# Group-normalised S5 state-space block with gated projection and residual

A Trainium2 kernel in raw Bass, and a series of changes to it. Each change is traced through the code, then its result is given.

The kernel handles 16 batches of 96 channels by 256 positions in two halves `H` of eight batches, each held as four tiles of 512 columns. Group statistics are combined, and centring is done, by matmuls on PE. The first layer norm feeds a diagonal state recurrence: `scan` runs inside blocks of eight steps on the vector engine, and `seed_sum`, `doubling` and `doubled` carry the state `Z` between blocks. The outputs then pass through a Gelu, a second layer norm, a gated projection and a residual sum. The eight PSUM banks are reused from stage to stage, and all ordering among the sync, scalar, vector, tensor and Pool engines comes from explicit semaphore increments and `wait_ge` thresholds.

## The inputs

The reference program's inputs, by name, type and shape:

~~~text
x: float32 [16, 96, 16, 16]
L0_conv_ln1_g: float32 [96]
L0_conv_ln1_b: float32 [96]
L0_conv_Lambda: float32 [48, 2]
L0_conv_Bmat: float32 [48, 96, 2]
L0_conv_Cmat: float32 [96, 48, 2]
L0_conv_D: float32 [96]
L0_conv_log_step: float32 [48]
L0_conv_ln2_g: float32 [96]
L0_conv_ln2_b: float32 [96]
L0_conv_W_enc: float32 [192, 96]
L0_conv_W_dec: float32 [96, 96]
~~~

## The kernel

This version passes the check below. Parts that the changes do not touch are left out, as marked.

~~~python
from contextlib import ExitStack
import concourse.bass as bass
from concourse import mybir
import numpy as np
ALU = mybir.AluOpType
ACT = mybir.ActivationFunctionType
F32 = mybir.dt.float32
BF16 = mybir.dt.bfloat16
I32 = mybir.dt.int32
B, C, L = 16, 96, 256
P2 = 96
T = 8
NA = L // T
HB = B // 2
HC = HB * L
RC = HB * NA
TILE = 512
NT = HC // TILE
RT = TILE // RC
CH = 128
NCH = HC // CH
QROW = 8
QSTRIP = 32
LOADS = ((0, 2), (2, 4), (4, 8), (8, 12), (12, 16))
WARM = (12, 1, 4, 2, 2)
WARM_N = 256
GROUP = 3
NGRP = GROUP * L
FIRST_PM = 2
GN_EPS = 1e-5
LN_EPS = 1e-5
POWERS = list(range(T + 1)) + [2 * T, 4 * T, 8 * T, 16 * T]
NK = len(POWERS)
K16 = POWERS.index(2 * T)
NX = 6
NDBL = 4
TWO_PI_HI = 6.28125
TWO_PI_MID = 0.0019340515136718750
TWO_PI_LO = 2 * np.pi - TWO_PI_HI - TWO_PI_MID
PI_BELOW = 3.1415925
ROUND = 1.5 * 2.0 ** 23
RSQRT_SEED = float(0x5F1FFFF9)
RSQRT_SCALE = 64.0 / 9.0
(LR, LI, LS, RHO, NRHO, G1, B1, DD, G2, B2, KV) = range(11)
NS = KV + NK
(M_NM, M_GD, M_GV, M_P, M_ID, M_SW, M_B, M_BS, M_C, M_CS, M_B1, M_WD, M_WE) = [96 * i for i in range(13)]
M_Z = M_WE + 192
ZW = QROW - 1 + QSTRIP
NM = M_Z + ZW
N_EARLY = M_SW
def s5_block(nc, x, small, mats, mask_in, out):
    ctx = ExitStack()
    with ctx:
        def sb(name, shape, dt=F32):
            return ctx.enter_context(nc.sbuf_tensor(name, shape, dt))
        def sem(name):
            return ctx.enter_context(nc.semaphore(name))
# ... lines 58 to 66 left out
        Z = sb("Z", [P2, 2, HB, NA])
# ... lines 68 to 73 left out
        bst = sb("bst", [96, C + 1])
        bt1 = sb("bt1", [96, C])
        um = sb("um", [C + 1, T, 96])
        yl = sb("yl", [96, 2, T, 96])
        dm = sb("dm", [96, 96])
        wm = sb("wm", [96, WARM_N])
        pm = sb("pm", [96, B, 96])
        bcm = sb("bcm", [128, NCH, 96], BF16)
        cmask = sb("cmask", [128, NCH + 2])
        vecs = sb("vecs", [96, 3])
        db = sb("db", [96, 1])
        tb = sb("tb", [96, 20, NK])
        sc = sb("sc", [96, 21])
# ... lines 87 to 93 left out
        ps = ctx.enter_context(nc.psum_tensor("ps", [128, 8, TILE], F32))
# ... lines 95 to 104 left out
        umat_done = sem("umat_done")
        um_ready = sem("um_ready")
        rotx_ready = sem("rotx_ready")
        yl_ready = sem("yl_ready")
        dm_ready = sem("dm_ready")
        db_ready = sem("db_ready")
        angle_unit_ready = sem("angle_unit_ready")
        cos_ready = sem("cos_ready")
        decay_ready = sem("decay_ready")
        pm_act = sem("pm_act")
        bcm_ready = sem("bcm_ready")
        vecs_done = sem("vecs_done")
        vecs_ready = sem("vecs_ready")
# ... lines 118 to 136 left out
        w_first = sem("w_first")
        w_local = [sem("w_local_a"), sem("w_local_b")]
        z_sum = sem("z_sum")
        z_seed = sem("z_seed")
        z_ready = sem("z_ready")
        y_done = sem("y_done")
        gl_ready = sem("gl_ready")
        y2_pool = sem("y2_pool")
        y2_vec = sem("y2_vec")
        enc_done = sem("enc_done")
        gz_ready = sem("gz_ready")
        zz_ready = sem("zz_ready")
        dec_done = sem("dec_done")
# ... lines 150 to 152 left out
        def bank(H, i):
            return ps[:, 4 * H + i, :]
        def cols(t, H, i, p=96):
            return t[0:p, H, TILE * i:TILE * (i + 1)]
        def rcols(t, H, b, p=96):
            return t[0:p, H, RC * b:RC * (b + 1)]
        def pair(t, j):
            return t.rearrange("c (b x) -> c b x", b=RT)[:, :, CH // RT * j:CH // RT * (j + 1)]
        def s(c, n=1):
            return sm[:, c:c + n]
        def m(c, n=96):
            return mt[:, c:c + n]
# ... lines 165 to 167 left out
        def tbl(k, n=NK, at=0):
            return tb[:, k, at:at + n]
        def scol(k):
            return sc[:, k:k + 1]
# ... lines 172 to 174 left out
        ZD = {(0, 0): (0, 0), (0, 1): (0, 2), (0, 2): (0, 1), (0, 3): (0, 3)} | {(1, i): (1, i) for i in range(NT)}
        block = ctx.enter_context(nc.Block())
        @block.sync
        def _(sp):
            for k, (first, last) in enumerate(LOADS):
                if last == B:
                    sp.dma_start(mt[:, N_EARLY:], mats[:, N_EARLY:]).then_inc(in_mats, 16)
                sp.dma_start(xs[:, first:last, :], x[:, first:last, :]).then_inc(in_x[k], 16)
                if last == HB:
                    sp.dma_start(mt[:, 0:N_EARLY], mats[:, 0:N_EARLY]).then_inc(in_early, 16)
            for n in range(2 * NT):
                H, i = divmod(n, NT)
                sp.wait_ge(out_ready, n + 1)
                sp.dma_start(out[:, 2 * n:2 * n + 2, :],
                             cols(ost, H, i).rearrange("c (n l) -> c n l", l=L)).then_inc(stored, 16)
            sp.wait_ge(stored, 16 * 2 * NT)
        @block.gpsimd
        def _(pool):
            n = [0]
            def chain(ins):
                n[0] += 1
                ins.then_inc(pool_chain, 1)
            def settle():
                pool.wait_ge(pool_chain, n[0])
            nc.gpsimd.memset(fx[96:97, :, :], 1.0).then_inc(ones_ready, 1)
            nc.gpsimd.memset(Z[:, :, :, 0:1], 0.0).then_inc(ones_ready, 1)
            def tt(o, a, b, op):
                chain(nc.gpsimd.tensor_tensor(o, a, b, op))
            def ts(o, a, s1, s2, op0, op1=None):
                if s2 is None:
                    chain(nc.gpsimd.tensor_scalar(o, a, s1, None, op0))
                else:
                    chain(nc.gpsimd.tensor_scalar(o, a, s1, s2, op0, op1))
            pool.wait_ge(in_small, 16)
            nc.gpsimd.tensor_tensor(db[:, :], s(DD), s(B1), ALU.mult).then_inc(db_ready, 1)
            pool.wait_ge(in_early, 16)
            nc.gpsimd.tensor_scalar(dm[:, :], m(M_ID), s(DD), None, ALU.mult).then_inc(dm_ready, 1)
            pool.wait_ge(angle_unit_ready, 1)
            ts(tbl(ANG), s(KV, NK), scol(TH), None, ALU.mult)
            settle()
# ... lines 215 to 223 left out
            nc.gpsimd.tensor_scalar(tbl(RED), tbl(ANG), PI_BELOW, -PI_BELOW, ALU.min,
                                    ALU.max).then_inc(angles_ready, 1)
            tt(scol(ABSI), scol(ABSI), scol(STEP), ALU.mult)
            settle()
            ts(scol(MASK), scol(ABSI), float(np.float32(2 * np.pi)) / 4, 2.0, ALU.is_lt, ALU.mult)
            pool.wait_ge(sines_ready, 2)
            tt(tbl(SH2), tbl(SH), tbl(SH), ALU.mult)
            settle()
            ts(tbl(CM1), tbl(SH2), -2.0, None, ALU.mult)
            settle()
            nc.gpsimd.tensor_scalar(tbl(COS), tbl(CM1), 1.0, None, ALU.add).then_inc(cos_ready, 1)
            nc.gpsimd.tensor_scalar(tbl(NSS), tbl(SIN), s(RHO), None, ALU.mult).then_inc(cos_ready, 1)
            pool.wait_ge(cos_ready, 2)
            tt(scol(MR), scol(MASK), s(NRHO), ALU.mult)
            ts(scol(MI), scol(MASK), -1.0, None, ALU.mult)
# ... lines 239 to 241 left out
            ts(tbl(SU), tbl(SIN), scol(MI), None, ALU.mult)
            pool.wait_ge(decay_ready, 1)
            for dst, unit in ((XCO, COS), (XSI, SSG)):
                ts(tbl(dst, 1, 0), tbl(unit, 1, T), tbl(RK, 1, 1), tbl(RK, 1, 0), ALU.mult, ALU.mult)
                ts(tbl(dst, 1, 1), tbl(unit, 1, K16), tbl(RK, 1, 1), tbl(RK, 1, T), ALU.mult, ALU.mult)
                tt(tbl(dst, 4, 2), tbl(unit, 4, K16), tbl(RK, 4, K16), ALU.mult)
            settle()
            pool.wait_ge(in_mats, 16)
            pool.wait_ge(pm_ready, FIRST_PM + HB)
            def combine(dst, mat_a, ca, mat_b, cb, n_mats):
                def mat(c):
                    return m(c).unsqueeze(1).broadcast_to([96, n_mats, 96])
                def coef(c):
                    return c.unsqueeze(2).broadcast_to([96, n_mats, 96])
                chain(nc.gpsimd.tensor_tensor(dst[:, 0], mat(mat_a), coef(ca), ALU.mult))
                chain(nc.gpsimd.tensor_tensor(dst[:, 1], mat(mat_b), coef(cb), ALU.mult))
                settle()
                return nc.gpsimd.tensor_tensor(dst[:, 0], dst[:, 0], dst[:, 1], ALU.add)
            def second_input(H):
                yv = y2[:, H, :].rearrange("c (m b) -> c b m", b=T)
                for i in (0, 2):
                    pool.wait_ge(gl_ready, NT * H + i + 1)
                    nc.gpsimd.tensor_tensor(
                        yv[:, RT * i:RT * (i + 1), :], cols(gl, H, i).rearrange("c (b m) -> c b m", b=RT),
                        cols(fx, H, i).rearrange("c (b m) -> c b m", b=RT), ALU.add).then_inc(y2_pool, 1)
            def residual(H):
                for i in range(NT):
                    pool.wait_ge(fy_ready, NT * H + i + 1)
                    nc.gpsimd.tensor_tensor(
                        cols(res, H, i), cols(fy, H, i),
                        xs[:, HB * H + 2 * i:HB * H + 2 * i + 2, :].rearrange("c n l -> c (n l)"),
                        ALU.add).then_inc(res_ready, 1)
            combine(yl, M_C, tbl(CU, T), M_CS, tbl(SU, T), T).then_inc(yl_ready, 1)
            combine(rotX, M_ID, tbl(XCO, NX), M_SW, tbl(XSI, NX), NX).then_inc(rotx_ready, 1)
            pool.wait_ge(yl_ready, 1)
            nc.gpsimd.tensor_tensor(yl[:, 1], yl[:, 0], tbl(RK, T).unsqueeze(2).broadcast_to([96, T, 96]),
                                    ALU.mult).then_inc(yl_ready, 1)
            for H in range(2):
                second_input(H)
                if H:
                    residual(0)
            residual(1)
        @block.scalar
        def _(act):
            act.dma_start(sm[:, :], small).then_inc(in_small, 16)
            act.dma_start(cmask[:, :], mask_in).then_inc(in_mask, 16)
            act.wait_ge(in_mask, 16)
            nc.scalar.activation(bcm[:, :, :], cmask[:, 0:NCH].unsqueeze(2).broadcast_to([128, NCH, 96]),
                                 ACT.Copy).then_inc(bcm_ready, 1)
            def sines():
                act.wait_ge(angles_ready, 1)
                nc.scalar.activation(tbl(SIN), tbl(RED), ACT.Sin).then_inc(sines_ready, 1)
                nc.scalar.activation(tbl(SH), tbl(RED), ACT.Sin, scale=0.5).then_inc(sines_ready, 1)
            def scale_centering(n):
                act.wait_ge(gn_shift, 1)
                nc.scalar.activation(pm[:, n, :], m(M_P), ACT.Copy,
                                     scale=gn[:, 0, G_SCALE, n:n + 1]).then_inc(pm_act, 1)
            def rotations():
                act.wait_ge(in_mats, 16)
                act.wait_ge(cos_ready, 2)
                for b in range(T):
                    nc.scalar.activation(rotC[:, b, :], m(M_ID), ACT.Copy, scale=tbl(COS, 1, b)).then_inc(rot_ready, 1)
            def group_bias(H):
                act.wait_ge(bias_done, H + 1)
                nc.scalar.activation(gn[:, H, G_BIAS, 0:HB], bank(1, 2 * H + 1)[0:96, 2 * HB:3 * HB],
                                     ACT.Copy).then_inc(bias_ready, 1)
            def evacuate_batch(H, n, t, func, ready):
                act.wait_ge(centered[0], HB * H + 2 * (n // 2) + 2)
                if n == 0:
                    act.wait_ge(bias_ready, H + 1)
                nc.scalar.activation(
                    t[:, H, :].rearrange("c (b n a) -> c n b a", b=T, n=HB)[:, n],
                    bank(H, n // 2)[0:96, L * (n % 2):L * (n % 2 + 1)].rearrange("c (a b) -> c b a", b=T),
                    func, bias=gn[:, H, G_BIAS, n:n + 1]).then_inc(ready, 1)
            def centered_values(H, first, last):
                for n in range(first, last):
                    evacuate_batch(H, n, xc, ACT.Identity, taken[0])
            def squares(H, first, last):
                for n in range(first, last):
                    evacuate_batch(H, n, sq, ACT.Square, squared[0])
            def evacuate(H):
                act.wait_ge(vecs_ready, 1)
                for i in range(NT):
                    act.wait_ge(centered[1], NT * H + i + 1)
                    nc.scalar.activation(cols(sq, H, i), bank(H, i)[0:96, :], ACT.Square,
                                         bias=vecs[:, 2:3]).then_inc(squared[1], 1)
                    nc.scalar.activation(cols(xc, H, i), bank(H, i)[0:96, :], ACT.Identity,
                                         bias=vecs[:, 2:3]).then_inc(taken[1], 1)
            def first_state(H):
                act.wait_ge(u_done, NT * H + 1)
                nc.scalar.activation(rcols(w, H, 0), bank(H, 0)[0:96, 0:RC], ACT.Copy).then_inc(w_first, 1)
            def seed(H):
                act.wait_ge(z_sum, (1 + NDBL) * H + 1)
                nc.scalar.activation(
                    Z[:, H, :, 1:], bank(H, NT - 1)[0:96, 0:RC].rearrange("p (n a) -> p n a", a=NA)[:, :, 1:],
                    ACT.Copy).then_inc(z_seed, 1)
            def gelu_y(H):
                act.wait_ge(db_ready, 1)
                for i in range(NT):
                    act.wait_ge(y_done, NT * H + i + 1)
                    nc.scalar.activation(cols(gl, H, i), bank(H, i)[0:96, :], ACT.Gelu,
                                         bias=db[:, 0:1]).then_inc(gl_ready, 1)
            def gelu_z(H, i):
                act.wait_ge(enc_done, NT * H + i + 1)
                nc.scalar.activation(cols(gz, H, i), bank(*Z2[H, i])[0:96, :], ACT.Gelu,
                                     bias=vecs[:, 1:2]).then_inc(gz_ready, 1)
            for n in range(FIRST_PM, HB):
                scale_centering(n)
            sines()
            group_bias(0)
            squares(0, 0, 2)
            centered_values(0, 0, 2)
            squares(0, 2, HB)
            centered_values(0, 2, HB)
            act.wait_ge(vecs_done, 1)
            nc.scalar.activation(vecs[:, :], bank(1, 1)[0:96, 0:3], ACT.Copy).then_inc(vecs_ready, 1)
            rotations()
            group_bias(1)
            squares(1, 0, 2)
            centered_values(1, 0, 2)
            squares(1, 2, 4)
            act.wait_ge(umat_done, 1)
            nc.scalar.activation(um[:, 0:5, :], bank(0, 2)[0:97, 0:480].rearrange("c (b j) -> c b j", j=96),
                                 ACT.Copy).then_inc(um_ready, 1)
            nc.scalar.activation(um[:, 5:8, :], bank(0, 3)[0:97, 0:288].rearrange("c (b j) -> c b j", j=96),
                                 ACT.Copy).then_inc(um_ready, 1)
            squares(1, 4, HB)
            centered_values(1, 2, HB)
            act.wait_ge(ones_ready, 2)
            first_state(0)
            seed(0)
            first_state(1)
            gelu_y(0)
            seed(1)
            evacuate(0)
            gelu_y(1)
            gelu_z(0, 0)
            evacuate(1)
            for i in range(1, NT):
# ... lines 381 to 384 left out
        def _(pe):
            def mm(o, lhsT, rhs, start=True, stop=True):
                return nc.tensor.matmul(o, lhsT, rhs, start=start, stop=stop)
            def group_mean(H):
                pe.wait_ge(gn_stats, HB * (H + 1))
                mm(bank(1, 2 * H)[0:96, 0:2 * HB].rearrange("c (n e) -> c n e", e=2), m(M_NM),
                   st[:, HB * H:HB * (H + 1), 1:5:3]).then_inc(gn_mean, 1)
            def group_variance(H):
                var = bank(1, 2 * H + 1)[0:96, 0:2 * HB].rearrange("c (n e) -> c n e", e=2)
                mm(var, m(M_GV), st[:, HB * H:HB * (H + 1), 2:6:3], stop=False)
                pe.wait_ge(gn_dev, H + 1)
                mm(var, m(M_GD), gdev[:, H], start=False).then_inc(gn_var, 1)
            def group_bias(H):
                pe.wait_ge(gn_shift, H + 1)
                mm(bank(1, 2 * H + 1)[0:96, 2 * HB:3 * HB], m(M_P), gn[:, H, G_SHIFT, 0:HB]).then_inc(bias_done, 1)
            def warm_up(count, free):
                for _ in range(count):
                    mm(free[0:96, 0:WARM_N], wm[:, 0:96], wm[:, :])
            def center_batch(H, n):
                if H:
                    pe.wait_ge(pm_ready, FIRST_PM + n + 1)
                elif n < FIRST_PM:
                    pe.wait_ge(pm_ready, n + 1)
                else:
                    pe.wait_ge(pm_act, n - FIRST_PM + 1)
                mm(bank(H, n // 2)[0:96, L * (n % 2):L * (n % 2 + 1)], pm[:, HB * H + n, :],
                   xs[:, HB * H + n, :]).then_inc(centered[0], 1)
            def center(H, i):
                mm(bank(H, i)[0:96, :], m(M_P), cols(y2, H, i)).then_inc(centered[1], 1)
            def variances(k, H, i):
                if i == 0:
                    pe.wait_ge(taken[k], NT * H + 1 if k else HB * H + 2)
                pe.wait_ge(squared[k], NT * H + i + 1 if k else HB * H + 2 * (i + 1))
                for g in range(NT):
                    tokens = cols(sq, H, i)[:, CH * g:CH * (g + 1)] if k else pair(cols(sq, H, g), i)
                    strip = bank(H, 0)[QSTRIP * g:QSTRIP * (g + 1), 0:CH]
                    last = mm(strip if k else strip.rearrange("c (b x) -> c b x", b=RT),
                              m(M_Z + QROW - 1 - i, QSTRIP), tokens, start=(i == 0), stop=(i == NT - 1))
                if i == NT - 1:
                    last.then_inc(variance[k], 1)
            def broadcast(k, H, between=None):
                pe.wait_ge(inv_ready[k], H + 1)
                for i in range(NT):
                    if k == 0:
                        pe.wait_ge(taken[0], HB * H + 2 * (i + 1))
                        if H == 0 and i == 2:
                            between()
                        if H == 0 and i >= 2:
                            pe.wait_ge(um_ready, i - 1)
                    else:
                        pe.wait_ge(taken[1], NT * H + i + 1)
                    for j in range(NT):
                        if k == 0:
                            last = mm(pair(bank(H, i)[0:96, :], j), bcm[:, NT * j + i, :],
                                      parts[:, H, :].rearrange("c (b x) -> c b x", b=RT))
                        else:
                            last = mm(bank(H, i)[0:96, CH * j:CH * (j + 1)], bcm[:, NT * i + j, :], parts[:, H, :])
                    last.then_inc(inv_bcast[k], 1)
            def inputs(H, i):
                pe.wait_ge(fx_ready, NT * H + i + 1)
                for j in range(RT):
                    b = RT * i + j
                    last = mm(bank(H, i)[0:96, RC * j:RC * (j + 1)], um[:, b, :], rcols(fx, H, b, 97))
                last.then_inc(u_done, 1)
            def seed_sum(H):
                pe.wait_ge(w_local[H], T - 1)
                pe.wait_ge(rotx_ready, 1)
                w7 = rcols(w, H, T - 1).rearrange("p (n a) -> p n a", a=NA)
                o = bank(H, NT - 1)[0:96, 0:RC].rearrange("p (n a) -> p n a", a=NA)
                mm(o[:, :, 1:], rotX[:, 0, 0, :], w7[:, :, 0:NA - 1], stop=False)
                mm(o[:, :, 2:], rotX[:, 0, 1, :], w7[:, :, 0:NA - 2], start=False).then_inc(z_sum, 1)
            def doubling(H, k):
                d = 2 ** (k + 1)
                pe.wait_ge(z_seed, H + 1)
                if k:
                    pe.wait_ge(z_ready, NDBL * H + k)
                o = bank(H, NT - 1)[0:96, 0:RC].rearrange("p (n a) -> p n a", a=NA)
                mm(o[:, :, d:], rotX[:, 0, 2 + k, :], Z[:, H, :, 0:NA - d]).then_inc(z_sum, 1)
            def direct(H, i):
                if i < NT - 1:
                    pe.wait_ge(w_local[H], RT * (i + 1) - 1)
                else:
                    pe.wait_ge(z_ready, NDBL * (H + 1))
                mm(bank(H, i)[0:96, :], dm[:, :], cols(fx, H, i), stop=False)
            def local_outputs(H, i):
                for j in range(RT):
                    b = RT * i + j
                    if b:
                        pe.wait_ge(w_local[H], b)
                    mm(bank(H, i)[0:96, RC * j:RC * (j + 1)], yl[:, 0, b, :], rcols(w, H, b),
                       start=False, stop=False)
            def carried_outputs(H, i):
                pe.wait_ge(z_ready, NDBL * (H + 1))
                for j in range(RT):
                    last = mm(bank(H, i)[0:96, RC * j:RC * (j + 1)], yl[:, 1, RT * i + j, :],
                              Z[:, H].rearrange("p n a -> p (n a)"), start=False, stop=(j == RT - 1))
                last.then_inc(y_done, 1)
            def encode(H, i):
                if H == 0:
                    pe.wait_ge(fy_ready, (2, 4, 4, 4)[i])
                    if i == 2:
                        pe.wait_ge(taken[1], NT + 3)
                    if i == 3:
                        pe.wait_ge(taken[1], 2 * NT)
                        pe.wait_ge(var_read, 4)
                else:
                    pe.wait_ge(fy_ready, NT + i + 1)
                    pe.wait_ge(out_ready, (1, 2, 3, 4)[i])
                mm(bank(*Z1[H, i])[0:96, :], m(M_WE), cols(fy, H, i))
                mm(bank(*Z2[H, i])[0:96, :], m(M_WE + 96), cols(fy, H, i)).then_inc(enc_done, 1)
            def decode(H, i):
                pe.wait_ge(zz_ready, NT * H + i + 1)
                mm(bank(*ZD[H, i])[0:96, :], m(M_WD), cols(zz, H, i)).then_inc(dec_done, 1)
            pe.wait_ge(wm_ready, 1)
            warm_up(WARM[0], bank(0, 3))
            pe.wait_ge(in_early, 16)
            group_mean(0)
            warm_up(WARM[1], bank(0, 3))
            group_variance(0)
            warm_up(WARM[2], bank(0, 3))
            center_batch(0, 0)
            center_batch(0, 1)
            group_bias(0)
            for n in range(2, HB):
                if n == 5:
                    group_mean(1)
                center_batch(0, n)
            group_variance(1)
            warm_up(WARM[3], bank(1, 0))
            pe.wait_ge(in_mats, 16)
            for i in range(NT):
                variances(0, 0, i)
            mm(bank(1, 1)[0:96, 0:1], m(M_WE), s(B2))
            mm(bank(1, 1)[0:96, 1:2], m(M_WE + 96), s(B2))
            mm(bank(1, 1)[0:96, 2:3], m(M_P), s(B1)).then_inc(vecs_done, 1)
            center_batch(1, 0)
            group_bias(1)
            center_batch(1, 1)
            pe.wait_ge(vecs_ready, 1)
            center_batch(1, 2)
            center_batch(1, 3)
            warm_up(WARM[4], bank(1, 2))
            pe.wait_ge(taken[0], HB)
            pe.wait_ge(bst_ready, 1)
            pe.wait_ge(rot_ready, T + 1)
            for part, first, last in ((2, 0, 5), (3, 5, 8)):
                o = bank(0, part)[0:97, 0:96 * (last - first)]
                mm(o, bst[:, :], rotS[:, first:last, :], stop=False)
# ... lines 533 to 540 left out
            variances(0, 1, 1)
            pe.wait_ge(ones_ready, 1)
            for i in range(NT):
                if i < 2:
                    variances(0, 1, i + 2)
                inputs(0, i)
            pe.wait_ge(dm_ready, 1)
            pe.wait_ge(yl_ready, 1)
            for i in range(NT - 1):
                direct(0, i)
                local_outputs(0, i)
            seed_sum(0)
            broadcast(0, 1)
            for i in range(NT):
                inputs(1, i)
                doubling(0, i)
            direct(0, NT - 1)
            local_outputs(0, NT - 1)
            pe.wait_ge(yl_ready, 2)
            for i in range(NT):
                carried_outputs(0, i)
            seed_sum(1)
            for i in range(NT - 1):
                direct(1, i)
                local_outputs(1, i)
            pe.wait_ge(y2_pool, 2)
            pe.wait_ge(y2_vec, 2)
            for i in range(NT):
                center(0, i)
                doubling(1, i)
            for i in range(NT):
                variances(1, 0, i)
# ... lines 573 to 593 left out
            encode(1, 1)
            encode(1, 2)
            decode(1, 0)
            encode(1, 3)
            decode(1, 1)
            decode(1, 2)
            decode(1, 3)
        @block.vector
        def _(dve):
            def stt(o, a, sca, b, op0, op1):
                return nc.vector.scalar_tensor_tensor(out=o, in0=a, scalar=sca, in1=b, op0=op0, op1=op1)
            def scaled(o, a, s1, s2, op0, op1=None):
                if s2 is None:
                    return nc.vector.tensor_scalar(o, a, s1, None, op0)
                return nc.vector.tensor_scalar(o, a, s1, s2, op0, op1)
            class Steps:
                def __init__(self, done):
                    self.done, self.count = done, 0
                def add(self, ins):
                    self.count += 1
                    ins.then_inc(self.done, 1)
                def settle(self):
                    dve.wait_ge(self.done, self.count)
                def next_stt(self, *a):
                    self.settle()
                    self.add(stt(*a))
                def next_ts(self, *a):
                    self.settle()
                    self.add(scaled(*a))
                def next_tt(self, *a):
                    self.settle()
                    self.add(nc.vector.tensor_tensor(*a))
            norm, par = Steps(norm_steps), Steps(par_steps)
            def statistics(H, q):
                for k, (first, _) in enumerate(LOADS):
                    if first == HB * H + q:
                        dve.wait_ge(in_x[k], 16)
                nc.vector.bn_stats(st[:, HB * H + q, :], xs[:, HB * H + q, :]).then_inc(gn_stats, 1)
            def inverse_root(y, v, t, u, between=lambda j: None):
                norm.next_ts(y.bitcast(I32), v.bitcast(I32), -0.5, RSQRT_SEED, ALU.mult, ALU.add)
                between(0)
# ... lines 635 to 670 left out
            def scale_centering(H, n):
                nc.vector.tensor_scalar(pm[:, HB * H + n, :], m(M_P), gn[:, H, G_SCALE, n:n + 1], None,
                                        ALU.mult).then_inc(pm_ready, 1)
            def inverse_sigma(k, H, between=lambda j: None):
                y, v, t, u = [rs[:, H, j, :] for j in range(4)]
                dve.wait_ge(variance[k], H + 1)
                scaled(v, bank(H, 0)[:, 0:CH], RSQRT_SCALE / C, RSQRT_SCALE * LN_EPS,
                       ALU.mult, ALU.add).then_inc(var_read, 1)
                dve.wait_ge(var_read, 2 * k + H + 1)
                between(-1)
                inverse_root(y, v, t, u, between)
                between(7)
                norm.next_ts(upper[:, H, :], y, 1.0, None, ALU.mult)
                between(8)
                dve.wait_ge(in_mask, 16)
                norm.next_stt(t, upper[:, H, :], cmask[:, NCH:NCH + 1], y, ALU.mult, ALU.add)
                between(9)
                norm.next_ts(upper[:, H, :], t, 1.0, None, ALU.mult)
                between(10)
                norm.settle()
                stt(parts[:, H, :], upper[:, H, :], cmask[:, NCH + 1:NCH + 2], t,
                    ALU.mult, ALU.add).then_inc(inv_ready[k], 1)
                between(11)
            def scale_tile(k, H, i, dst, gain, ready):
                dve.wait_ge(inv_bcast[k], NT * H + i + 1)
                stt(cols(dst, H, i), cols(xc, H, i), gain, bank(H, i)[0:96, :],
                    ALU.mult, ALU.mult).then_inc(ready, 1)
            def scan(H, b):
                dve.wait_ge(u_done, NT * H + b // RT + 1)
                if b == 1:
                    dve.wait_ge(w_first, H + 1)
                else:
                    dve.wait_ge(w_local[H], b - 1)
                stt(rcols(w, H, b), rcols(w, H, b - 1), tbl(RK, 1, 1),
                    bank(H, b // RT)[0:96, RC * (b % RT):RC * (b % RT + 1)],
                    ALU.mult, ALU.add).then_inc(w_local[H], 1)
            def doubled(H, k):
                d = 2 ** (k + 1)
                dve.wait_ge(z_sum, (1 + NDBL) * H + k + 2)
                o = bank(H, NT - 1)[0:96, 0:RC].rearrange("p (n a) -> p n a", a=NA)
                zd = Z[:, H, :, d:]
                nc.vector.tensor_tensor(zd, zd, o[:, :, d:], ALU.add).then_inc(z_ready, 1)
            def gate(H, i):
                dve.wait_ge(gz_ready, NT * H + i + 1)
                stt(cols(zz, H, i), bank(*Z1[H, i])[0:96, :], vecs[:, 0:1], cols(gz, H, i),
                    ALU.add, ALU.mult).then_inc(zz_ready, 1)
            def finish(H, i):
                dve.wait_ge(dec_done, NT * H + i + 1)
                dve.wait_ge(res_ready, NT * H + i + 1)
                stt(cols(ost, H, i), bank(*ZD[H, i])[0:96, :], s(B2), cols(res, H, i),
                    ALU.add, ALU.add).then_inc(out_ready, 1)
            def step_chain():
                par.next_stt(scol(REC), s(LS), -1.0, s(LS), ALU.mult, ALU.max)
# ... lines 724 to 797 left out
            def step_chain_on(count):
                for _ in range(count):
                    next(steps, None)
# ... lines 801 to 803 left out
            for q in range(HB):
                statistics(0, q)
                step_chain_on(1)
            dve.wait_ge(in_early, 16)
            statistics(1, 0)
            group_norm(0, lambda j: step_chain_on(1), lambda: (statistics(1, 1), statistics(1, 2)))
# ... lines 810 to 815 left out
            for n in range(3):
                scale_centering(1, n)
            dve.wait_ge(in_mats, 16)
            dve.wait_ge(cos_ready, 2)
            nc.vector.tensor_tensor(rotS[:, :, :], m(M_SW).unsqueeze(1).broadcast_to([96, T, 96]),
                                    tbl(NSS, T).unsqueeze(2).broadcast_to([96, T, 96]),
# ... lines 822 to 827 left out
            def second_input(H, i):
                dve.wait_ge(gl_ready, NT * H + i + 1)
                yv = y2[:, H, :].rearrange("c (m b) -> c b m", b=T)
                nc.vector.tensor_tensor(
                    yv[:, RT * i:RT * (i + 1), :], cols(gl, H, i).rearrange("c (b m) -> c b m", b=RT),
                    cols(fx, H, i).rearrange("c (b m) -> c b m", b=RT), ALU.add).then_inc(y2_vec, 1)
            for i in range(NT):
                scale_tile(0, 0, i, fx, s(G1), fx_ready)
            scan(0, 1)
            scan(0, 2)
            inverse_sigma(0, 1, lambda j: scan(0, j + 3) if 0 <= j < T - 3 else None)
            scale_tile(0, 1, 0, fx, s(G1), fx_ready)
            for i in range(NT):
                if i < NT - 1:
                    scale_tile(0, 1, i + 1, fx, s(G1), fx_ready)
                doubled(0, i)
            for b in range(1, T):
                scan(1, b)
            second_input(0, 1)
            second_input(0, 3)
            for k in range(NDBL):
                doubled(1, k)
            inverse_sigma(1, 0)
            second_input(1, 1)
            for i in range(NT):
                if i == 2:
                    second_input(1, 3)
                scale_tile(1, 0, i, fy, s(G2), fy_ready)
            dve.wait_ge(vecs_ready, 1)
            gate(0, 0)
            gate(0, 1)
# ... lines 859 to 869 left out
            gate(1, 1)
            gate(1, 2)
            finish(1, 0)
            gate(1, 3)
            finish(1, 1)
            finish(1, 2)
            finish(1, 3)
def mode_rows(a):
    return np.concatenate([a, a])
def constants():
    eye = np.eye(96, dtype=np.float32)
    groups = np.kron(np.eye(96 // GROUP), np.ones((GROUP, GROUP))).astype(np.float32)
    swap = np.roll(eye, 48, axis=1)
    rho = np.repeat(np.array([-1.0, 1.0], np.float32), 48)
    z = np.zeros((96, ZW), np.float32)
    z[:, [QROW - 1, 2 * QROW - 1, 3 * QROW - 1]] = 1.0
    mask = np.zeros((128, NCH + 2), np.float32)
    for row in range(128):
        strip, third, line = row // QSTRIP, row % QSTRIP // QROW, row % QROW
        if third < 3 and line < NT:
            mask[row, NT * line + strip] = 1.0
        mask[row, NCH] = -1.0 if third else 0.0
        mask[row, NCH + 1] = -1.0 if third > 1 else 0.0
    return (-groups / np.float32(2 * GROUP), groups * np.float32(L / 2 / NGRP), groups / np.float32(NGRP),
            eye - np.float32(1.0 / C), eye, swap, z, rho, mask)
def kernel(x, L0_conv_ln1_g, L0_conv_ln1_b, L0_conv_Lambda, L0_conv_Bmat, L0_conv_Cmat, L0_conv_D,
# ... lines 896 to 903 left out
    powers = np.tile(np.array(POWERS, np.float32), (96, 1))
# ... lines 905 to 911 left out
    mats = np.concatenate([minus_mean, means_weight, var_weight, center, eye, swap, b_own, b_swapped, c_own, c_swapped,
                           np.tile(b1, (96, 1)), wd.T, we.T, z], 1)
# ... lines 914 to 920 left out
    aps = {k: nc.dram_tensor(k, a.shape, mybir.dt.from_np(a.dtype), kind="ExternalInput").ap()
           for k, a in arrays.items()}
    out = nc.dram_tensor("out_dram", (B, C, L), F32, kind="ExternalOutput").ap()
# ... lines 924 to 928 left out
~~~

## The check

Each version is built for the chip and then run in the instruction-level simulator with its race detector on. The run must end, and the outputs must be finite and agree with the reference within bounds. A version can fail by a data race (a PSUM bank conflict among them), a semaphore race, a deadlock, NaN or inf, wrong values, a read of memory that it has not written, or a refusal by the build. The simulator fills memory that was never written with NaN and refuses most reads of bytes that still belong to an earlier tile.

## Change 1, to the kernel above

~~~diff
--- before.py
+++ after.py
@@ -77,6 +77,7 @@
         yl = sb("yl", [96, 2, T, 96])
         dm = sb("dm", [96, 96])
         wm = sb("wm", [96, WARM_N])
+        sn = sb("sn", [96, 1])
         pm = sb("pm", [96, B, 96])
         bcm = sb("bcm", [128, NCH, 96], BF16)
         cmask = sb("cmask", [128, NCH + 2])
@@ -140,6 +141,7 @@
         z_seed = sem("z_seed")
         z_ready = sem("z_ready")
         y_done = sem("y_done")
+        y_direct = sem("y_direct")
         gl_ready = sem("gl_ready")
         y2_pool = sem("y2_pool")
         y2_vec = sem("y2_vec")
@@ -285,6 +287,8 @@
         def _(act):
             act.dma_start(sm[:, :], small).then_inc(in_small, 16)
             act.dma_start(cmask[:, :], mask_in).then_inc(in_mask, 16)
+            act.wait_ge(wm_ready, 1)
+            nc.scalar.activation(sn[:, :], wm[:, 0:1], ACT.Sin)
             act.wait_ge(in_mask, 16)
             nc.scalar.activation(bcm[:, :, :], cmask[:, 0:NCH].unsqueeze(2).broadcast_to([128, NCH, 96]),
                                  ACT.Copy).then_inc(bcm_ready, 1)
@@ -338,8 +342,11 @@
             def gelu_y(H):
                 act.wait_ge(db_ready, 1)
                 for i in range(NT):
-                    act.wait_ge(y_done, NT * H + i + 1)
-                    nc.scalar.activation(cols(gl, H, i), bank(H, i)[0:96, :], ACT.Gelu,
+                    if H:
+                        act.wait_ge(y_done, NT + i + 1)
+                    else:
+                        act.wait_ge(y_direct, i + 1)
+                    nc.scalar.activation(cols(gl, H, i), bank(H, i)[0:96, :] if H else cols(gl, H, i), ACT.Gelu,
                                          bias=db[:, 0:1]).then_inc(gl_ready, 1)
             def gelu_z(H, i):
                 act.wait_ge(enc_done, NT * H + i + 1)
@@ -366,9 +373,9 @@
             nc.scalar.activation(um[:, 5:8, :], bank(0, 3)[0:97, 0:288].rearrange("c (b j) -> c b j", j=96),
                                  ACT.Copy).then_inc(um_ready, 1)
             squares(1, 4, HB)
-            centered_values(1, 2, HB)
             act.wait_ge(ones_ready, 2)
             first_state(0)
+            centered_values(1, 2, HB)
             seed(0)
             first_state(1)
             gelu_y(0)
@@ -472,7 +479,7 @@
                     if b:
                         pe.wait_ge(w_local[H], b)
                     mm(bank(H, i)[0:96, RC * j:RC * (j + 1)], yl[:, 0, b, :], rcols(w, H, b),
-                       start=False, stop=False)
+                       start=(H == 0 and j == 0), stop=False)
             def carried_outputs(H, i):
                 pe.wait_ge(z_ready, NDBL * (H + 1))
                 for j in range(RT):
@@ -547,14 +554,14 @@
             pe.wait_ge(dm_ready, 1)
             pe.wait_ge(yl_ready, 1)
             for i in range(NT - 1):
-                direct(0, i)
+                pe.wait_ge(w_local[0], RT * (i + 1) - 1)
                 local_outputs(0, i)
             seed_sum(0)
             broadcast(0, 1)
             for i in range(NT):
                 inputs(1, i)
                 doubling(0, i)
-            direct(0, NT - 1)
+            pe.wait_ge(z_ready, NDBL)
             local_outputs(0, NT - 1)
             pe.wait_ge(yl_ready, 2)
             for i in range(NT):
@@ -710,6 +717,10 @@
                 o = bank(H, NT - 1)[0:96, 0:RC].rearrange("p (n a) -> p n a", a=NA)
                 zd = Z[:, H, :, d:]
                 nc.vector.tensor_tensor(zd, zd, o[:, :, d:], ALU.add).then_inc(z_ready, 1)
+            def direct_term(i):
+                dve.wait_ge(y_done, i + 1)
+                stt(cols(gl, 0, i), cols(fx, 0, i), s(DD), bank(0, i)[0:96, :],
+                    ALU.mult, ALU.add).then_inc(y_direct, 1)
             def gate(H, i):
                 dve.wait_ge(gz_ready, NT * H + i + 1)
                 stt(cols(zz, H, i), bank(*Z1[H, i])[0:96, :], vecs[:, 0:1], cols(gz, H, i),
@@ -833,9 +844,10 @@
                     cols(fx, H, i).rearrange("c (b m) -> c b m", b=RT), ALU.add).then_inc(y2_vec, 1)
             for i in range(NT):
                 scale_tile(0, 0, i, fx, s(G1), fx_ready)
-            scan(0, 1)
-            scan(0, 2)
-            inverse_sigma(0, 1, lambda j: scan(0, j + 3) if 0 <= j < T - 3 else None)
+            for b in range(1, T):
+                scan(0, b)
+            inverse_sigma(0, 1)
+            dve.wait_ge(taken[0], 2 * HB)
             scale_tile(0, 1, 0, fx, s(G1), fx_ready)
             for i in range(NT):
                 if i < NT - 1:
@@ -843,6 +855,9 @@
                 doubled(0, i)
             for b in range(1, T):
                 scan(1, b)
+                if b % 2 and b > 1:
+                    direct_term(b // 2 - 1)
+            direct_term(NT - 1)
             second_input(0, 1)
             second_input(0, 3)
             for k in range(NDBL):
~~~

The change adds an early `Sin` into `sn`, moves the first half's `D` term from PE into `direct_term` on the vector engine, and reorders `first_state(0)`, the scans and `centered_values(1, 2, HB)`. Two things are to be checked: whether `start=(H == 0 and j == 0)` leaves each `bank(0, i)` holding only its output sums, and whether all of `xc` that `scale_tile(0, 1, i, ...)` reads is written first.

`local_outputs(0, i)` issues two matmuls of 256 columns into `bank(0, i)`, j = 0 with start on and j = 1 with start off. The Trainium skill's PSUM page states that a starting matmul clears the written bits of its whole bank over the quadrants it writes, and that a later one overwrites where the bit is clear. Both cover partitions 0 to 95, so j = 1 overwrites the old inputs and `carried_outputs` adds to both halves. Waits for `w_local[0]` 1, 3 and 5, and `z_ready` 4 for bank 3, put the old readers first. Only output sums remain.

`evacuate_batch` spreads a batch over all eight blocks, so every `cols(xc, 1, i)` holds parts of eight batches. `inv_bcast[0]` at 5 implies only `taken[0]` 10. `dve.wait_ge(taken[0], 2 * HB)` asks for 16, every increment of both halves, ahead of all four reads. `centered_values(1, 2, HB)` waits for `centered[0]` up to 16, which `squares(1, 4, HB)` has already passed. `first_state(0)`, now ahead of it, waits for `u_done` 1, and the printed waits in front of that increment ask for at most `taken[0]` 10, so it finishes.

Verdict: it passes the check.

Result: the version passed the check.

## Change 2, to the kernel above

This one passes the check and is taken as given; a later change starts from it.

~~~diff
--- before.py
+++ after.py
@@ -22,7 +22,7 @@
 QROW = 8
 QSTRIP = 32
 LOADS = ((0, 2), (2, 4), (4, 8), (8, 12), (12, 16))
-WARM = (12, 1, 4, 2, 2)
+WARM = (12, 1, 4, 3, 1, 2)
 WARM_N = 256
 GROUP = 3
 NGRP = GROUP * L
@@ -180,8 +180,6 @@
                 if last == B:
                     sp.dma_start(mt[:, N_EARLY:], mats[:, N_EARLY:]).then_inc(in_mats, 16)
                 sp.dma_start(xs[:, first:last, :], x[:, first:last, :]).then_inc(in_x[k], 16)
-                if last == HB:
-                    sp.dma_start(mt[:, 0:N_EARLY], mats[:, 0:N_EARLY]).then_inc(in_early, 16)
             for n in range(2 * NT):
                 H, i = divmod(n, NT)
                 sp.wait_ge(out_ready, n + 1)
@@ -247,7 +245,7 @@
                 tt(tbl(dst, 4, 2), tbl(unit, 4, K16), tbl(RK, 4, K16), ALU.mult)
             settle()
             pool.wait_ge(in_mats, 16)
-            pool.wait_ge(pm_ready, FIRST_PM + HB)
+            pool.wait_ge(inv_ready[0], 1)
             def combine(dst, mat_a, ca, mat_b, cb, n_mats):
                 def mat(c):
                     return m(c).unsqueeze(1).broadcast_to([96, n_mats, 96])
@@ -284,14 +282,14 @@
         @block.scalar
         def _(act):
             act.dma_start(sm[:, :], small).then_inc(in_small, 16)
+            act.dma_start(mt[:, 0:N_EARLY], mats[:, 0:N_EARLY]).then_inc(in_early, 16)
             act.dma_start(cmask[:, :], mask_in).then_inc(in_mask, 16)
             act.wait_ge(in_mask, 16)
             nc.scalar.activation(bcm[:, :, :], cmask[:, 0:NCH].unsqueeze(2).broadcast_to([128, NCH, 96]),
                                  ACT.Copy).then_inc(bcm_ready, 1)
-            def sines():
-                act.wait_ge(angles_ready, 1)
-                nc.scalar.activation(tbl(SIN), tbl(RED), ACT.Sin).then_inc(sines_ready, 1)
-                nc.scalar.activation(tbl(SH), tbl(RED), ACT.Sin, scale=0.5).then_inc(sines_ready, 1)
+            act.wait_ge(angles_ready, 1)
+            nc.scalar.activation(tbl(SIN), tbl(RED), ACT.Sin).then_inc(sines_ready, 1)
+            nc.scalar.activation(tbl(SH), tbl(RED), ACT.Sin, scale=0.5).then_inc(sines_ready, 1)
             def scale_centering(n):
                 act.wait_ge(gn_shift, 1)
                 nc.scalar.activation(pm[:, n, :], m(M_P), ACT.Copy,
@@ -347,14 +345,11 @@
                                      bias=vecs[:, 1:2]).then_inc(gz_ready, 1)
             for n in range(FIRST_PM, HB):
                 scale_centering(n)
-            sines()
             group_bias(0)
             squares(0, 0, 2)
             centered_values(0, 0, 2)
             squares(0, 2, HB)
             centered_values(0, 2, HB)
-            act.wait_ge(vecs_done, 1)
-            nc.scalar.activation(vecs[:, :], bank(1, 1)[0:96, 0:3], ACT.Copy).then_inc(vecs_ready, 1)
             rotations()
             group_bias(1)
             squares(1, 0, 2)
@@ -369,6 +364,8 @@
             centered_values(1, 2, HB)
             act.wait_ge(ones_ready, 2)
             first_state(0)
+            act.wait_ge(vecs_done, 1)
+            nc.scalar.activation(vecs[:, :], bank(1, 1)[0:96, 0:3], ACT.Copy).then_inc(vecs_ready, 1)
             seed(0)
             first_state(1)
             gelu_y(0)
@@ -431,6 +428,8 @@
                             between()
                         if H == 0 and i >= 2:
                             pe.wait_ge(um_ready, i - 1)
+                        if H == 1 and i == 1:
+                            pe.wait_ge(vecs_ready, 1)
                     else:
                         pe.wait_ge(taken[1], NT * H + i + 1)
                     for j in range(NT):
@@ -514,16 +513,12 @@
             pe.wait_ge(in_mats, 16)
             for i in range(NT):
                 variances(0, 0, i)
-            mm(bank(1, 1)[0:96, 0:1], m(M_WE), s(B2))
-            mm(bank(1, 1)[0:96, 1:2], m(M_WE + 96), s(B2))
-            mm(bank(1, 1)[0:96, 2:3], m(M_P), s(B1)).then_inc(vecs_done, 1)
+            warm_up(WARM[4], bank(1, 0))
             center_batch(1, 0)
             group_bias(1)
-            center_batch(1, 1)
-            pe.wait_ge(vecs_ready, 1)
-            center_batch(1, 2)
-            center_batch(1, 3)
-            warm_up(WARM[4], bank(1, 2))
+            for n in range(1, 4):
+                center_batch(1, n)
+            warm_up(WARM[5], bank(1, 2))
             pe.wait_ge(taken[0], HB)
             pe.wait_ge(bst_ready, 1)
             pe.wait_ge(rot_ready, T + 1)
@@ -544,6 +539,10 @@
                 if i < 2:
                     variances(0, 1, i + 2)
                 inputs(0, i)
+            pe.wait_ge(taken[0], HB + 4)
+            mm(bank(1, 1)[0:96, 0:1], m(M_WE), s(B2))
+            mm(bank(1, 1)[0:96, 1:2], m(M_WE + 96), s(B2))
+            mm(bank(1, 1)[0:96, 2:3], m(M_P), s(B1)).then_inc(vecs_done, 1)
             pe.wait_ge(dm_ready, 1)
             pe.wait_ge(yl_ready, 1)
             for i in range(NT - 1):
~~~

## Change 3, on top of change 2

~~~diff
--- before.py
+++ after.py
@@ -180,12 +180,16 @@
                 if last == B:
                     sp.dma_start(mt[:, N_EARLY:], mats[:, N_EARLY:]).then_inc(in_mats, 16)
                 sp.dma_start(xs[:, first:last, :], x[:, first:last, :]).then_inc(in_x[k], 16)
-            for n in range(2 * NT):
+            for n in range(2 * NT - 1):
                 H, i = divmod(n, NT)
                 sp.wait_ge(out_ready, n + 1)
                 sp.dma_start(out[:, 2 * n:2 * n + 2, :],
                              cols(ost, H, i).rearrange("c (n l) -> c n l", l=L)).then_inc(stored, 16)
-            sp.wait_ge(stored, 16 * 2 * NT)
+            for n in range(B - 2, B):
+                sp.wait_ge(out_ready, n - HB + 2)
+                sp.dma_start(out[:, n:n + 1, :],
+                             ost[:, 1, L * (n - HB):L * (n - HB + 1)].unsqueeze(1)).then_inc(stored, 16)
+            sp.wait_ge(stored, 16 * (2 * NT + 1))
         @block.gpsimd
         def _(pool):
             n = [0]
@@ -596,7 +600,10 @@
             encode(1, 3)
             decode(1, 1)
             decode(1, 2)
-            decode(1, 3)
+            pe.wait_ge(zz_ready, 2 * NT)
+            for j in range(2):
+                mm(bank(1 - j, 3 * (1 - j))[0:96, 0:L], m(M_WD),
+                   cols(zz, 1, 3)[:, L * j:L * (j + 1)]).then_inc(dec_done, 1)
         @block.vector
         def _(dve):
             def stt(o, a, sca, b, op0, op1):
@@ -872,7 +879,11 @@
             gate(1, 3)
             finish(1, 1)
             finish(1, 2)
-            finish(1, 3)
+            dve.wait_ge(res_ready, 2 * NT)
+            for j in range(2):
+                dve.wait_ge(dec_done, 2 * NT + j)
+                stt(cols(ost, 1, 3)[:, L * j:L * (j + 1)], bank(1 - j, 3 * (1 - j))[0:96, 0:L], s(B2),
+                    cols(res, 1, 3)[:, L * j:L * (j + 1)], ALU.add, ALU.add).then_inc(out_ready, 1)
 def mode_rows(a):
     return np.concatenate([a, a])
 def constants():
~~~

The change splits the last tile's decode, final addition and store into two halves, with the second decode half placed in `bank(0, 0)`. Two things are to be checked: whether every earlier reader of `bank(0, 0)` and `bank(1, 3)` has finished once `zz_ready` reaches `2 * NT`, and whether the `dec_done`, `out_ready` and `stored` thresholds match the added increments.

Both halves are decoded behind `pe.wait_ge(zz_ready, 2 * NT)`. `zz_ready` 8 counts all eight `gate` calls, and `gate(1, 3)` itself waits for `gz_ready` 8, so every read through `Z1` and `Z2` has ended, whichever banks they name. `finish(0, 0)` also reads `bank(0, 0)`, through `ZD`. The store loop takes tile 0 at `out_ready` 1, so that addition gives the first increment. `encode(1, 3)`, earlier on the tensor queue, waits for `out_ready` 4 and for `fy_ready` 8, which ends the normalisation reads. Both banks are free.

Seven whole decodes bring `dec_done` to 7, and the halves raise it to 8 and 9, as `dve.wait_ge(dec_done, 2 * NT + j)` asks. `out_ready` goes from 7 to 8 and 9. The sync engine waits for `n - HB + 2`, which is 8 for batch 14 and 9 for batch 15, and stores columns 1536 to 1791 and 1792 to 2047. Seven stores plus two give 9 × 16 = 144, equal to `16 * (2 * NT + 1)`.

Verdict: it passes the check.

Result: the version passed the check.

## Change 4, to the kernel above

~~~diff
--- before.py
+++ after.py
@@ -77,6 +77,7 @@
         yl = sb("yl", [96, 2, T, 96])
         dm = sb("dm", [96, 96])
         wm = sb("wm", [96, WARM_N])
+        sn = sb("sn", [96, 1])
         pm = sb("pm", [96, B, 96])
         bcm = sb("bcm", [128, NCH, 96], BF16)
         cmask = sb("cmask", [128, NCH + 2])
@@ -108,6 +109,7 @@
         yl_ready = sem("yl_ready")
         dm_ready = sem("dm_ready")
         db_ready = sem("db_ready")
+        w_full = sem("w_full")
         angle_unit_ready = sem("angle_unit_ready")
         cos_ready = sem("cos_ready")
         decay_ready = sem("decay_ready")
@@ -182,12 +184,16 @@
                 sp.dma_start(xs[:, first:last, :], x[:, first:last, :]).then_inc(in_x[k], 16)
                 if last == HB:
                     sp.dma_start(mt[:, 0:N_EARLY], mats[:, 0:N_EARLY]).then_inc(in_early, 16)
-            for n in range(2 * NT):
+            for n in range(2 * NT - 1):
                 H, i = divmod(n, NT)
                 sp.wait_ge(out_ready, n + 1)
                 sp.dma_start(out[:, 2 * n:2 * n + 2, :],
                              cols(ost, H, i).rearrange("c (n l) -> c n l", l=L)).then_inc(stored, 16)
-            sp.wait_ge(stored, 16 * 2 * NT)
+            for n in range(B - 2, B):
+                sp.wait_ge(out_ready, n - HB + 2)
+                sp.dma_start(out[:, n:n + 1, :],
+                             ost[:, 1, L * (n - HB):L * (n - HB + 1)].unsqueeze(1)).then_inc(stored, 16)
+            sp.wait_ge(stored, 16 * (2 * NT + 1))
         @block.gpsimd
         def _(pool):
             n = [0]
@@ -285,6 +291,8 @@
         def _(act):
             act.dma_start(sm[:, :], small).then_inc(in_small, 16)
             act.dma_start(cmask[:, :], mask_in).then_inc(in_mask, 16)
+            act.wait_ge(wm_ready, 1)
+            nc.scalar.activation(sn[:, :], wm[:, 0:1], ACT.Sin)
             act.wait_ge(in_mask, 16)
             nc.scalar.activation(bcm[:, :, :], cmask[:, 0:NCH].unsqueeze(2).broadcast_to([128, NCH, 96]),
                                  ACT.Copy).then_inc(bcm_ready, 1)
@@ -366,11 +374,12 @@
             nc.scalar.activation(um[:, 5:8, :], bank(0, 3)[0:97, 0:288].rearrange("c (b j) -> c b j", j=96),
                                  ACT.Copy).then_inc(um_ready, 1)
             squares(1, 4, HB)
-            centered_values(1, 2, HB)
             act.wait_ge(ones_ready, 2)
             first_state(0)
+            centered_values(1, 2, HB)
             seed(0)
             first_state(1)
+            nc.scalar.activation(sn[:, :], wm[:, 0:1], ACT.Gelu)
             gelu_y(0)
             seed(1)
             evacuate(0)
@@ -466,13 +475,15 @@
                 else:
                     pe.wait_ge(z_ready, NDBL * (H + 1))
                 mm(bank(H, i)[0:96, :], dm[:, :], cols(fx, H, i), stop=False)
-            def local_outputs(H, i):
+            def local_outputs(H, i, last_part=False):
                 for j in range(RT):
                     b = RT * i + j
                     if b:
                         pe.wait_ge(w_local[H], b)
-                    mm(bank(H, i)[0:96, RC * j:RC * (j + 1)], yl[:, 0, b, :], rcols(w, H, b),
-                       start=False, stop=False)
+                    last = mm(bank(H, i)[0:96, RC * j:RC * (j + 1)], yl[:, 0, b, :], rcols(w, H, b),
+                              start=False, stop=last_part and j == RT - 1)
+                if last_part:
+                    last.then_inc(y_done, 1)
             def carried_outputs(H, i):
                 pe.wait_ge(z_ready, NDBL * (H + 1))
                 for j in range(RT):
@@ -555,14 +566,16 @@
                 inputs(1, i)
                 doubling(0, i)
             direct(0, NT - 1)
-            local_outputs(0, NT - 1)
             pe.wait_ge(yl_ready, 2)
-            for i in range(NT):
+            for i in range(NT - 1):
                 carried_outputs(0, i)
-            seed_sum(1)
+            pe.wait_ge(w_full, RT)
+            local_outputs(0, NT - 1, True)
             for i in range(NT - 1):
                 direct(1, i)
                 local_outputs(1, i)
+                if i == 0:
+                    seed_sum(1)
             pe.wait_ge(y2_pool, 2)
             pe.wait_ge(y2_vec, 2)
             for i in range(NT):
@@ -597,7 +610,10 @@
             encode(1, 3)
             decode(1, 1)
             decode(1, 2)
-            decode(1, 3)
+            pe.wait_ge(zz_ready, 2 * NT)
+            for j in range(2):
+                mm(bank(1 - j, 3 * (1 - j))[0:96, 0:L], m(M_WD),
+                   cols(zz, 1, 3)[:, L * j:L * (j + 1)]).then_inc(dec_done, 1)
         @block.vector
         def _(dve):
             def stt(o, a, sca, b, op0, op1):
@@ -710,6 +726,10 @@
                 o = bank(H, NT - 1)[0:96, 0:RC].rearrange("p (n a) -> p n a", a=NA)
                 zd = Z[:, H, :, d:]
                 nc.vector.tensor_tensor(zd, zd, o[:, :, d:], ALU.add).then_inc(z_ready, 1)
+            def complete(H, b):
+                dve.wait_ge(z_ready, NDBL * (H + 1))
+                stt(rcols(w, H, b), Z[:, H].rearrange("p n a -> p (n a)"), tbl(RK, 1, b), rcols(w, H, b),
+                    ALU.mult, ALU.add).then_inc(w_full, 1)
             def gate(H, i):
                 dve.wait_ge(gz_ready, NT * H + i + 1)
                 stt(cols(zz, H, i), bank(*Z1[H, i])[0:96, :], vecs[:, 0:1], cols(gz, H, i),
@@ -833,9 +853,10 @@
                     cols(fx, H, i).rearrange("c (b m) -> c b m", b=RT), ALU.add).then_inc(y2_vec, 1)
             for i in range(NT):
                 scale_tile(0, 0, i, fx, s(G1), fx_ready)
-            scan(0, 1)
-            scan(0, 2)
-            inverse_sigma(0, 1, lambda j: scan(0, j + 3) if 0 <= j < T - 3 else None)
+            for b in range(1, T):
+                scan(0, b)
+            inverse_sigma(0, 1)
+            dve.wait_ge(taken[0], 2 * HB)
             scale_tile(0, 1, 0, fx, s(G1), fx_ready)
             for i in range(NT):
                 if i < NT - 1:
@@ -843,6 +864,8 @@
                 doubled(0, i)
             for b in range(1, T):
                 scan(1, b)
+                if b in (2, 3):
+                    complete(0, T - 4 + b)
             second_input(0, 1)
             second_input(0, 3)
             for k in range(NDBL):
@@ -873,7 +896,11 @@
             gate(1, 3)
             finish(1, 1)
             finish(1, 2)
-            finish(1, 3)
+            dve.wait_ge(res_ready, 2 * NT)
+            for j in range(2):
+                dve.wait_ge(dec_done, 2 * NT + j)
+                stt(cols(ost, 1, 3)[:, L * j:L * (j + 1)], bank(1 - j, 3 * (1 - j))[0:96, 0:L], s(B2),
+                    cols(res, 1, 3)[:, L * j:L * (j + 1)], ALU.add, ALU.add).then_inc(out_ready, 1)
 def mode_rows(a):
     return np.concatenate([a, a])
 def constants():
~~~

The change folds the carried state into two `w` blocks through `complete`, adds dummy `Sin` and `Gelu` activations, reorders `seed_sum(1)`, `first_state(0)` and the scans, and halves the last tile. Two things are to be checked: whether `complete` rewrites `w` after its old readers and before `local_outputs(0, NT - 1, True)`, and whether `bank(0, 0)` is free when the last tile's second half is decoded.

`complete(0, 6)` and `complete(0, 7)` follow `scan(1, 2)` and `scan(1, 3)`. The old blocks 6 and 7 are read by `scan(0, 7)` and `seed_sum(0)`; the earlier `local_outputs` calls read blocks 0 to 5. `complete` waits for `z_ready` 4, and `doubled(0, 3)` waited for `z_sum` 5, which includes the increment of `seed_sum(0)`, itself behind `w_local[0]` 7. `pe.wait_ge(w_full, RT)` asks for both rewrites before the last `local_outputs`. The scans between need `u_done` 6 and `w_first` 2, which rest on matmuls queued ahead of that wait. `yl[:, 1]` is `yl[:, 0]` times `tbl(RK, T)`, so scaling `Z` by the same column keeps the sum.

`zz_ready` 8 means that all eight gates have read `Z1`, and `gate(1, 3)` waited for `gz_ready` 8, so all `Z2` reads are over. `finish(0, 0)` gives `out_ready` 1, at which tile 0 is stored, and `encode(1, 3)` waits for 4 and for `fy_ready` 8. `bank(0, 0)` has no reader left.

Verdict: it passes the check.

Result: the version passed the check.

## Change 5, on top of change 3

~~~diff
--- before.py
+++ after.py
@@ -509,7 +509,7 @@
             center_batch(0, 1)
             group_bias(0)
             for n in range(2, HB):
-                if n == 5:
+                if n == 6:
                     group_mean(1)
                 center_batch(0, n)
             group_variance(1)
@@ -882,7 +882,7 @@
             dve.wait_ge(res_ready, 2 * NT)
             for j in range(2):
                 dve.wait_ge(dec_done, 2 * NT + j)
-                stt(cols(ost, 1, 3)[:, L * j:L * (j + 1)], bank(1 - j, 3 * (1 - j))[0:96, 0:L], s(B2),
+                stt(cols(ost, 1, 3)[:, L * j:L * (j + 1)], bank(*ZD[1, 3])[0:96, L * j:L * (j + 1)], s(B2),
                     cols(res, 1, 3)[:, L * j:L * (j + 1)], ALU.add, ALU.add).then_inc(out_ready, 1)
 def mode_rows(a):
     return np.concatenate([a, a])
~~~

The change issues `group_mean(1)` one batch later among the `center_batch(0, n)` calls, and makes the last tile's final additions address their PSUM input through `ZD[1, 3]`. Two things are to be checked: whether both halves read by the final `stt` are the bank and columns that the split decode wrote, and whether `center_batch(0, 5)` is ordered without the `gn_stats` wait ahead of it.

The decode is unchanged and writes `bank(1 - j, 3 * (1 - j))[0:96, 0:L]`: columns 0 to 255 of `bank(1, 3)` for j = 0, and columns 0 to 255 of `bank(0, 0)` for j = 1. `ZD[1, 3]` is (1, 3), so the changed `stt` reads columns 0 to 255 of `bank(1, 3)` for j = 0, which match, and columns 256 to 511 of the same bank for j = 1. No half of this decode writes those. They are not blank: `inputs(1, 3)` filled all 512 columns earlier, and the Trainium skill's PSUM page states that a starting matmul clears bits, not data. The wait for `dec_done` 9 is met, and the read returns old numbers while the product in `bank(0, 0)` goes unread.

`center_batch(0, 5)` waits for `pm_act` 4, and `group_mean(0)` had waited for `gn_stats` 8, so its operands are ordered. The fault is the second half alone: columns 256 to 511 of the last tile are batch 15, which is stored as stale PSUM plus `s(B2)` plus the residual.

Verdict: it gives wrong values.

Result: the version gave wrong values.

~~~text
output 0 (16, 96, 16, 16): relative error 1.518e-01 (under 2e-2 is asked for); farthest at (15, 91, 10, 5): -2.844205617904663 for 2.6616690158843994
~~~
